# A change to a kernel

A Trainium2 kernel in raw Bass. Each change is traced through the code before it is run; then its result is given, and at the end why.

## The inputs

From the reference program:

~~~python
kernel_name = 'mk_macaron_d1_jaxref_r8_19df3a'
~~~

The reference program's inputs, by name, type and shape:

~~~text
L0_attn_x: float32 [2, 1024, 256]
L0_attn_Wq: float32 [256, 256]
L0_attn_Wk: float32 [256, 256]
L0_attn_Wv: float32 [256, 256]
L0_attn_Wo: float32 [256, 256]
L0_attn_Wg1: float32 [256, 16]
L0_attn_Wg2: float32 [16, 256]
L0_attn_norm_weight: float32 [256]
L0_ffn_gate_weight: float32 [32, 256]
L0_ffn_w1: float32 [32, 128, 256]
L0_ffn_w2: float32 [32, 256, 128]
L0_ffn_w3: float32 [32, 128, 256]
L0_ffn_sw1: float32 [256, 256]
L0_ffn_sw2: float32 [256, 256]
L0_ffn_sw3: float32 [256, 256]
~~~

## The kernel

This version passes the check below. Parts that the changes do not touch are left out, as marked.

~~~python
import numpy as np
import concourse.bass as bass
from concourse import mybir
from contextlib import ExitStack
F32 = mybir.dt.float32
F16 = mybir.dt.float16
I32 = mybir.dt.int32
ALU = mybir.AluOpType
ACT = mybir.ActivationFunctionType
AX = mybir.AxisListType
P = 128
B, N, H = 2, 1024, 256
T = B * N
NT = T // P
KC = H // P
E, I = 32, 128
NG, TOPG, TOPK = 8, 3, 6
EG = E // NG
SI = 256
HEADS, HD = 16, 16
HC = P // HD
CH = N // P
# ... lines 23 to 25 left out
LN_EPS, RMS_EPS = 1e-5, 1e-6
WG = KC * 2 * EG * I
R = 4
TB, KS = 512, SI // P
QKV = 3 * H + HEADS
def constant_layout():
# ... lines 32 to 34 left out
    for name, width in parts:
        where[name] = (at, width)
        at += width
    return where, at
CONST, CONST_W = constant_layout()
def wait(eng, sem, value):
    if not (isinstance(value, int) and value <= 0):
# ... lines 42 to 50 stand in the diff
    def __call__(self, ins):
        self.n, self.k = self.n + 1, self.k + 1
        ins.then_inc(self.sem, 1)
        self.eng.wait_ge(self.sem, self.n)
    def loop(self, turns, steps, body, start=0):
        before = self.n
        with self.eng.Fori(start, start + turns) as it:
            self.n, self.k = it * steps + (before - start * steps), 0
            body(it)
            assert self.k == steps, (self.k, steps)
        self.n = before + turns * steps
def program(nc, x_in, w13_in, w2_in, gate_in, sw13_in, sw2_in, wqkv_in, wg2_in, wo_in, nw_in,
            const_in, out, table, y_table):
    ctx = ExitStack()
    with ctx:
        def sb(name, shape, dt=F32):
            return ctx.enter_context(nc.sbuf_tensor(name, shape, dt))
        def sem(name):
            return ctx.enter_context(nc.semaphore(name))
        bank = [ctx.enter_context(nc.psum_tensor(f"bank{i}", [P, 512], F32)) for i in range(8)]
# ... lines 71 to 76 left out
        def piece(width):
            nonlocal at
            at += width
            return small[:, at - width:at]
# ... lines 81 to 86 stand in the diff
        ident = c("ident")
        s_c, s_small, s_big = sem("s_c"), sem("s_small"), sem("s_big")
        s_x = [sem(f"s_x{q}") for q in range(4)]
        N_SMALL, N_BIG = 7, NG + 1
        def load_all(sp):
            cut = CONST["decay_k"][0]
            sp.dma_start(const[:, 0:cut], const_in[:, 0:cut]).then_inc(s_c, 16)
            xr = x_in.rearrange("(t p) h -> p t h", p=P)
            for q in range(4):
                a, b = q * NT // 4, (q + 1) * NT // 4
                sp.dma_start(x[:, a * H:b * H].rearrange("p (t h) -> p t h", h=H), xr[:, a:b, :]).then_inc(s_x[q], 16)
            sp.dma_start(gate, gate_in).then_inc(s_c, 16)
# ... lines 99 to 136 stand in the diff
                def sem(name):
                    return ctx.enter_context(nc.semaphore(f"{name}_{f}"))
                slots = sb("slots", [P, ST], I32)
                combine = sb("combine", [P, NT * TOPG], I32)
# ... lines 141 to 158 stand in the diff
                    sem(n) for n in ("s_h", "s_hc", "s_g", "s_y", "s_yc", "s_xa"))
                E16, G16, W3 = NT * E, NT * NG, NT * TOPG
                sc, msk, t1, t2, wts, ones = (sb(n, [P, E16]) for n in ("sc", "msk", "t1", "t2", "wts", "ones"))
                top, red, red2 = sb("top", [P, NT * 8]), sb("red", [P, NT]), sb("red2", [P, NT])
# ... lines 163 to 165 left out
                start, end = sb("start", [P, NG]), sb("end", [P, NG])
# ... lines 167 to 170 left out
                s1, s3, gT = (sb(n, [P, KS * TB]) for n in ("s1", "s3", "gT"))
# ... lines 172 to 178 left out
                with nc.Block() as block:
                    @block.sync
                    def _(sp):
                        if f == 0:
                            load_all(sp)
                        for u in range(R):
                            sp.sem_inc(s_st[u], 16)
                        with sp.Fori(0, NT // R) as it:
                            for u in range(R):
# ... lines 188 to 193 stand in the diff
                        for u in range(R):
                            wait(sp, s_st[u], NT // R * 16 + 16)
                        wait(sp, s_wst, 16)
# ... lines 197 to 211 stand in the diff
                            nc.gpsimd.tensor_tensor(gT[:, :], s1[:, :], s3[:, :], ALU.mult).then_inc(s_g, 1)
                            for u in range(4):
                                i = it * 4 + u
                                wait(pool, s_yc, i + 1)
                                nc.gpsimd.tensor_tensor(x[:, i * H:(i + 1) * H], x[:, i * H:(i + 1) * H],
                                                        ys[u % 2][:, :], ALU.add).then_inc(s_xa, 1)
                    @block.scalar
                    def _(act):
                        act.sem_inc(s_xt, 2)
                        with act.Fori(0, NT // R) as it:
                            for u in range(R):
                                i = it * R + u
                                wait(act, s_tr, i + 1 + R)
                                wait(act, s_lg, i + 1)
                                wait(act, s_xnT, i + 1)
                                nc.scalar.copy(xt[u][:, :], bTs[u % 2][:, 0:H]).then_inc(s_xt, 1)
# ... lines 228 to 246 left out
                                outputs(it - 1)
                        outputs(T // TB - 1)
                    @block.vector
# ... lines 250 to 269 stand in the diff
                        nc.vector.tensor_tensor(v3(t1[:, :], E), lg, wide(red[:, :], E), ALU.subtract
                                                ).then_inc(s_d, 1)
                        wait(dve, s_e, 1)
                        ch(nc.vector.tensor_reduce(red[:, :], v3(sc[:, :], E), AX.X, ALU.add))
# ... lines 274 to 345 left out
                        nc.vector.tensor_tensor(v3(wts[:, :], E), v3(wts[:, :], E), wide(red[:, :], E),
                                                ALU.mult).then_inc(s_wt, 1)
# ... lines 348 to 350 left out
                    def _(pe):
                        pe.sem_inc(s_tr, R)
                        pe.sem_inc(s_lg, R)
                        pe.sem_inc(s_idx, 2)
                        wait(pe, s_c, 32)
                        def transpose_tile(i, u):
                            wait(pe, s_xn, i + 1)
                            wait(pe, s_xt, i + 1)
# ... lines 359 to 361 left out
                            last.then_inc(s_tr, 1)
                        def logits(i, u):
                            wait(pe, s_xt, i + 3)
# ... lines 365 to 378 left out
                        def shared_in(it, m):
                            if it == 0 and m == 0:
                                wait(pe, s_xnT, NT + R)
# ... lines 382 to 435 left out
        def experts(f, sem, slots, group):
            with ExitStack() as mem:
                def sb(name, shape, dt=F32):
                    return mem.enter_context(nc.sbuf_tensor(f"{name}_{f}", shape, dt))
                rows = [sb(f"rows{u}", [P, ROW]) for u in range(R)]
                window = [sb(f"window{u}", [P, R], I32) for u in range(2)]
                xt = [sb(f"ext{u}", [P, H]) for u in range(2)]
# ... lines 443 to 446 left out
                s_win, s_go = sem("s_win"), sem("s_go")
                s_rows = [sem(f"s_rows{u}") for u in range(R)]
                s_free = sem("s_free")
                s_xp, s_xt, s_h, s_s, s_g, s_gp, s_gt, s_yp, s_y = (
# ... lines 451 to 454 left out
                with nc.Block() as block:
                    @block.gpsimd
                    def _(pool):
                        with pool.Fori(0, ST // (2 * R)) as it:
                            for w in range(2):
                                nc.gpsimd.tensor_copy(window[w][:, :], slots[:, bass.ds(it * 2 * R + w * R, R)]
                                                      ).then_inc(s_win, 1)
                                wait(pool, s_win, it * 2 + w + 1)
                                for u in range(R):
                                    hold(pool, s_free, it * 2 * R + w * R + u + 1, s_go)
                                    pool.indirect_dma_start(
                                        out=rows[u][:, :], out_offset=None, in_=table,
                                        in_offset=bass.IndirectOffsetOnAxis(ap=window[w][:, u:u + 1], axis=0)
                                    ).then_inc(s_rows[u], 16)
                    @block.tensor
                    def _(pe):
# ... lines 471 to 506 left out
                        def step(t, u, q, mid=True, out=True, ahead=True):
                            up(t, u)
                            if mid:
                                transpose_mid(t - 1, u - 1)
                            if ahead:
                                transpose_in(t + 1, (u + 1) % R, q + (u == R - 1))
                            if out:
                                down(t - 2, u - 2)
# ... lines 515 to 527 left out
                    def _(act):
                        act.sem_inc(s_xt, 1)
                        act.sem_inc(s_y, 1)
                        def copy_in(t, u):
                            wait(act, s_xp, t + 1)
                            wait(act, s_h, t - 1)
                            nc.scalar.copy(xt[u % 2][:, :], bX[:, 0:H]).then_inc(s_xt, 1)
                        def step(t, u, yq, out=True, tile=True, ahead=True):
                            if tile:
                                wait(act, s_h, t + 1)
                                wait(act, s_g, t + 1)
                                nc.scalar.activation(s1[u % 2][:, :], bH1[u % 2][:, :], ACT.Silu).then_inc(s_s, 1)
                            if tile and ahead:
                                copy_in(t + 1, u + 1)
                            if out:
                                wait(act, s_yp, t - 1)
                                wait(act, s_yst[(u - 2) % R], yq * 16 + 16)
                                nc.scalar.copy(y[(u - 2) % R][:, :], bY[:, 0:H]).then_inc(s_y, 1)
                        copy_in(0, 0)
                        for t in range(R):
                            step(t, t, 0, t > 1)
                        with act.Fori(1, ST // R - 1) as it:
                            for u in range(R):
                                step(it * R + u, u, it - (u < 2))
                        for u in range(R):
                            step(ST - R + u, u, ST // R - 1 - (u < 2), ahead=u < R - 1)
                        step(ST, 0, ST // R - 1, tile=False)
                        step(ST + 1, 1, ST // R - 1, tile=False)
                    @block.vector
                    def _(dve):
                        dve.sem_inc(s_g, 2)
                        dve.sem_inc(s_gt, 1)
                        dve.sem_inc(s_free, R)
                        def product(t, u):
# ... lines 562 to 571 left out
                            dve.sem_inc(s_free, 1)
# ... lines 573 to 586 left out
                    def _(sp):
                        for u in range(R):
                            sp.sem_inc(s_yst[u], 16)
                        with sp.Fori(0, ST // R) as it:
                            for u in range(R):
                                wait(sp, s_y, it * R + u + 2)
                                sp.dma_start(y_table[bass.ds((it * R + u) * P, P), :], y[u][:, :]
# ... lines 594 to 604 stand in the diff
                    def _(pool):
                        with pool.Fori(0, NT // 2) as it:
                            for u in range(2):
                                wait(pool, s_add, it * 2 + u + 1)
                                nc.gpsimd.tensor_copy(window[u][:, :], combine[:, bass.ds((it * 2 + u) * TOPG, TOPG)]
                                                      ).then_inc(s_win, 1)
                                hold(pool, s_win, it * 2 + u + 1, s_go)
                                for k in range(TOPG):
                                    pool.indirect_dma_start(
                                        out=rows[u * TOPG + k][:, :], out_offset=None, in_=y_table,
                                        in_offset=bass.IndirectOffsetOnAxis(ap=window[u][:, k:k + 1], axis=0)
                                    ).then_inc(s_rows[u * TOPG + k], 16)
                    @block.vector
                    def _(dve):
                        ch = Chain(dve, sem("b_ch"))
                        dve.sem_inc(s_add, 2)
                        def body(it):
                            for u in range(2):
                                xs = x[:, bass.ds((it * 2 + u) * H, H)]
                                for k in range(TOPG):
                                    wait(dve, s_rows[u * TOPG + k], it * 16 + 16)
# ... lines 626 to 632 stand in the diff
                def pair(name, width, rows=P):
# ... lines 634 to 647 stand in the diff
                                     "oa wo xa").split())
                bXT, bQK, bV, bGate, bTT, bS, bO = bank[0], bank[1], bank[2], bank[3], bank[4], bank[5:7], bank[7]
                def heads(ap):
                    return ap.rearrange("p (h d) -> p h d", d=HD)
                def run(stages, loop):
                    def step(n, b):
                        for stage, ahead in stages:
# ... lines 655 to 664 stand in the diff
                    def _(pe):
                        def loop(first, end, body):
                            with pe.Fori(first, end) as n:
                                body(n)
                        for s, k in ((tx_ok, 2), (proj_ok, 2), (gate_ok, 2), (tt_ok, 2), (o_ok, 2), (ot_ok, 2), (wo_ok, 2)):
                            pe.sem_inc(s, k)
                        def transpose_x(n, b, j):
                            wait(pe, xn_ok, j + 1)
                            wait(pe, xt_ok, j + 1)
                            wait(pe, oa_ok, j + 1)
# ... lines 675 to 677 left out
                        def project(n, b, j):
                            wait(pe, xt_ok, j + 2)
                            wait(pe, qk_ok, j + 2)
                            wait(pe, sig_ok, j + 1)
# ... lines 682 to 692 left out
                        def gate_out(n, b, j):
                            wait(pe, sig_ok, j + 2)
                            wait(pe, sg_ok, j + 1)
# ... lines 696 to 698 left out
                        def transpose_qk(n, b, j):
                            wait(pe, rot_ok, j + 3)
                            wait(pe, qt_ok, j + 1)
# ... lines 702 to 704 left out
                        def scores(n, b, j):
                            wait(pe, qt_ok, j + 2)
# ... lines 707 to 712 left out
                        def output(n, b, j):
                            wait(pe, qd_ok, j + 3)
                            wait(pe, u_ok, j + 2)
# ... lines 716 to 728 left out
                            for k in range(KC):
                                last = nc.tensor.matmul(bO[:, k * P:(k + 1) * P], kd[b][:, k * P:(k + 1) * P],
                                                        v[b][:, k * P:(k + 1) * P], start=True, stop=True)
# ... lines 732 to 757 stand in the diff
                            wait(act, proj_ok, j + 1)
# ... lines 759 to 774 stand in the diff
                            wait(act, qd_ok, j + 1)
                            nc.scalar.copy(qT[b][:, :], bTT[:, 0:H])
                            nc.scalar.copy(kT[b][:, :], bTT[:, H:2 * H])
# ... lines 778 to 782 left out
                            last.then_inc(qt_ok, 1)
                        def copy_ot(n, b, j):
                            wait(act, ot_ok, j + 3)
                            wait(act, wo_ok, j + 1)
                            for k in range(KC):
# ... lines 788 to 801 stand in the diff
                            for a in range(2):
                                o, i = a * HD // 2, (1 - a) * HD // 2
                                s = const[:, bass.ds(n * HD + (CONST["sin"][0] + o), HD // 2)]
# ... lines 805 to 808 left out
                        def decayed_k(n, b, j):
                            wait(pool, rot_ok, j + 3)
                            wait(pool, o_ok, j + 1)
                            nc.gpsimd.tensor_tensor(heads(kd[b][:, :]), heads(rot[b][:, H:2 * H]),
                                                    c("decay_k").unsqueeze(2).broadcast_to([P, HEADS, HD]), ALU.mult
                                                    ).then_inc(kd_ok, 1)
                        def decayed_q(n, b, j):
                            wait(pool, qt_ok, j + 2)
# ... lines 817 to 827 stand in the diff
                        for s, k in ((qk_ok, 2), (rot_ok, 2), (sm_ok, 2), (u_ok, 2), (xa_ok, 3)):
# ... lines 829 to 845 stand in the diff
                            wait(dve, qk_ok, j + 3)
                            cos = const[:, bass.ds(n * HD + CONST["cos"][0], HD)]
                            nc.vector.tensor_tensor(heads(rot[b][:, :]), heads(qk[b][:, :]),
                                                    cos.unsqueeze(1).broadcast_to([P, 2 * HEADS, HD]), ALU.mult
                                                    ).then_inc(cos_ok, 1)
                        def rotate(n, b, j):
                            wait(dve, cos_ok, j + 1)
                            wait(dve, swap_ok, j + 3)
                            nc.vector.tensor_tensor(rot[b][:, :], rot[b][:, :], swap[b][:, :], ALU.add).then_inc(rot_ok, 1)
                        def decay_scores(r):
                            def stage(n, b, j):
# ... lines 857 to 859 left out
                                nc.vector.tensor_tensor(score[b][:, r * 4 * P:(r + 1) * 4 * P], bS[r % 2][:, :],
                                                        c("decay", r * 4 * P, (r + 1) * 4 * P), ALU.mult
                                                        ).then_inc(sm_ok, 1)
                            return stage
# ... lines 864 to 882 stand in the diff
                                                    rs[b][:, :].unsqueeze(2).broadcast_to([P, HEADS, HD]), ALU.mult
                                                    ).then_inc(xg_ok, 1)
                        def add(n, b, j):
                            wait(dve, wo_ok, j + 3)
# ... lines 887 to 905 stand in the diff
    slope = (2.0 ** (-8.0 * (np.arange(HEADS) + 1.0) / HEADS))
    half = HD // 2
    theta = (10000.0 ** (-2.0 * np.arange(half) / HD)).astype(np.float32)
# ... lines 909 to 958 left out
~~~

## The check

Each version is built for the chip and then run in the instruction-level simulator with its race detector on. The run must end, and the outputs must be finite and agree with the reference within bounds. A version can fail by a data race, a semaphore race, a deadlock, NaN or inf, wrong values, a read of memory that it has not written, or a refusal by the build. The simulator fills memory that was never written with NaN and refuses most reads of bytes that still belong to an earlier tile.

## Change 1, to the kernel above

~~~diff
--- before.py
+++ after.py
@@ -42,9 +42,9 @@
         eng.wait_ge(sem, value)
 def last_of(value, most):
     return min(value, most) if isinstance(value, int) else value
-def hold(pool, sem, value, held):
-    wait(pool, sem, value)
-    pool.sem_inc(held, 1)
+def hold(eng, sem, value, held):
+    wait(eng, sem, value)
+    eng.sem_inc(held, 1)
 class Chain:
     def __init__(self, eng, sem):
         self.eng, self.sem, self.n, self.k = eng, sem, 0, 0
@@ -81,6 +81,7 @@
         gate, sw13, sw2 = piece(KC * E), piece(KC * 2 * SI), piece(2 * H)
         wqkv, wo, nw = piece(KC * QKV), piece(KC * H), piece(KC)
         wg2 = sb("wg2", [HEADS, H])
+        half, eps_ln, eps_rms = sb("half", [P, HEADS]), sb("eps_ln", [P, 1]), sb("eps_rms", [P, HEADS])
         def c(name, a=0, b=None):
             o, w = CONST[name]
             return const[:, o + a:o + (w if b is None else b)]
@@ -99,38 +100,21 @@
             for dst, src in ((sw13, sw13_in), (sw2, sw2_in), (wqkv, wqkv_in), (wo, wo_in), (nw, nw_in),
                              (wg2[:, :], wg2_in), (const[:, cut:], const_in[:, cut:])):
                 sp.dma_start(dst, src).then_inc(s_small, 16)
+        def load_experts(sp):
             for g in range(NG):
                 sp.dma_start(w13[:, g * WG:(g + 1) * WG], w13_in[:, g * WG:(g + 1) * WG]).then_inc(s_big, 16)
             sp.dma_start(w2[:, :], w2_in).then_inc(s_big, 16)
-        def norm_steps(dve, ch, st, mv, s_var, s_rstd, first=False):
-            if first:
-                for q in range(4):
-                    wait(dve, s_x[q], 16)
-                    for i in range(q * NT // 4, (q + 1) * NT // 4):
-                        nc.vector.bn_stats(st[:, i * 6:(i + 1) * 6], x[:, i * H:(i + 1) * H]).then_inc(ch.sem, 1)
-            else:
-                with dve.Fori(0, NT // R) as it:
-                    for u in range(R):
-                        nc.vector.bn_stats(st[:, bass.ds(it * R * 6 + u * 6, 6)], x[:, bass.ds(it * R * H + u * H, H)]
-                                           ).then_inc(ch.sem, 1)
-            ch.n += NT
-            wait(dve, ch.sem, ch.n)
-            s3 = st[:, :].rearrange("p (t k) -> p t k", k=6)
-            var, mean, tmp = mv[:, 0:NT], mv[:, NT:2 * NT], mv[:, 3 * NT:4 * NT]
-            ch(nc.vector.tensor_tensor(tmp, s3[:, :, 1], s3[:, :, 4], ALU.subtract))
-            ch(nc.vector.scalar_tensor_tensor(tmp, tmp, 0.25, tmp, ALU.mult, ALU.mult))
-            ch(nc.vector.tensor_tensor(mean, s3[:, :, 1], s3[:, :, 4], ALU.add))
-            ch(nc.vector.tensor_scalar(mean, mean, 0.5, None, ALU.mult))
-            ch(nc.vector.tensor_tensor(var, s3[:, :, 2], s3[:, :, 5], ALU.add))
-            nc.vector.scalar_tensor_tensor(var, var, 1.0 / H, tmp, ALU.mult, ALU.add
-                                           ).then_inc(s_var, 1)
-            wait(dve, s_rstd, 1)
-        def rstd_steps(pool, chp, mv, s_var, s_rstd, half):
-            wait(pool, s_var, 1)
-            chp(nc.gpsimd.tensor_scalar(mv[:, 0:NT], mv[:, 0:NT], LN_EPS, None, ALU.add))
-            nc.gpsimd.tensor_tensor(mv[:, 2 * NT:3 * NT], mv[:, 0:NT], half, ALU.pow
-                                    ).then_inc(s_rstd, 1)
-        def ffn(f):
+        def statistics(dve, ch, i, st, mv, s_var, held):
+            ch(nc.vector.bn_stats(st[:, :], x[:, bass.ds(i * H, H)]))
+            dve.sem_inc(held, 1)
+            nc.vector.bn_aggr(mv[:, :], st[:, :]).then_inc(s_var, 1)
+        def inverse_root(chp, out, value, width, eps, ready):
+            chp(nc.gpsimd.tensor_tensor(out[:, 0:width], value, eps, ALU.add))
+            nc.gpsimd.tensor_tensor(out[:, 0:width], out[:, 0:width], half[:, 0:width], ALU.pow).then_inc(ready, 1)
+        def normalise(out, i, mv, rs):
+            return nc.vector.tensor_scalar(out, x[:, bass.ds(i * H, H)], mv[:, 0:1], rs[:, 0:1],
+                                           ALU.subtract, ALU.mult)
+        def ffn(f, then):
             with ExitStack() as mem:
                 def sb(name, shape, dt=F32):
                     return mem.enter_context(nc.sbuf_tensor(f"{name}_{f}", shape, dt))
@@ -141,18 +125,19 @@
                 group = sb("group", [P, ST], I32)
                 route(f, sem, slots, combine, group)
                 experts(f, sem, slots, group)
-                gather_back(f, sem, combine)
+                then(combine)
         def route(f, sem, slots, combine, group):
             with ExitStack() as mem:
                 def sb(name, shape, dt=F32):
                     return mem.enter_context(nc.sbuf_tensor(f"{name}_{f}", shape, dt))
-                st, mv, half = sb("st", [P, NT * 6]), sb("mv", [P, 4 * NT]), sb("half", [P, NT])
+                st, mv, rs = ([sb(f"{n}{u}", [P, w]) for u in range(R)] for n, w in (("st", 6), ("mv", 2), ("rs", 1)))
                 xn = [sb(f"xn{u}", [P, H]) for u in range(R)]
                 xt = [sb(f"xt{u}", [P, H]) for u in range(R)]
                 xnT = sb("xnT", [P, KC * T])
                 s_var, s_rstd, s_ch, s_chp = sem("s_var"), sem("s_rstd"), sem("s_ch"), sem("s_chp")
                 s_xn, s_tr, s_xt, s_xnT, s_lg = (sem(n) for n in ("s_xn", "s_tr", "s_xt", "s_xnT", "s_lg"))
                 s_st = [sem(f"s_st{u}") for u in range(R)]
+                s_held, s_heldv = sem("s_held"), sem("s_heldv")
                 s_d, s_e, s_wt, s_wst = sem("s_d"), sem("s_e"), sem("s_wt"), sem("s_wst")
                 s_gm, s_pos, s_oh, s_idx = sem("s_gm"), sem("s_pos"), sem("s_oh"), sem("s_idx")
                 s_h, s_hc, s_g, s_y, s_yc, s_xa = (
@@ -188,6 +173,8 @@
                                 wait(sp, s_xn, it * R + u + 1)
                                 sp.dma_start(table[bass.ds((it * R + u) * P, P), 0:H], xn[u][:, :]
                                              ).then_inc(s_st[u], 16)
+                        if f == 0:
+                            load_experts(sp)
                         wait(sp, s_wt, 1)
                         sp.dma_start(table.rearrange("(t p) r -> p t r", p=P)[:, :, H:ROW], v3(wts[:, :], E)
                                      ).then_inc(s_wst, 16)
@@ -197,15 +184,29 @@
                     @block.gpsimd
                     def _(pool):
                         chp = Chain(pool, s_chp)
-                        chp(nc.gpsimd.memset(half[:, :], -0.5))
-                        rstd_steps(pool, chp, mv, s_var, s_rstd, half[:, :])
-                        with pool.Fori(0, NT // R) as it:
+                        if f == 0:
+                            nc.gpsimd.memset(half[:, :], -0.5)
+                            nc.gpsimd.memset(eps_ln[:, :], LN_EPS)
+                            chp(nc.gpsimd.memset(eps_rms[:, :], RMS_EPS))
+                        def rstd(i, u):
+                            wait(pool, s_var, i + 1)
+                            inverse_root(chp, rs[u], mv[u][:, 1:2], 1, eps_ln[:, :], s_rstd)
+                        def keep(i, u):
+                            hold(pool, s_xt, i + 3, s_held)
+                            nc.gpsimd.tensor_copy(
+                                xnT[:, :].rearrange("p (c t) -> p c t", c=KC)[:, :, bass.ds(i * P, P)],
+                                xt[u][:, :].rearrange("p (c t) -> p c t", c=KC)).then_inc(s_xnT, 1)
+                        rstd(0, 0)
+                        rstd(1, 1)
+                        def body(it):
                             for u in range(R):
-                                i = it * R + u
-                                wait(pool, s_xt, i + 3)
-                                nc.gpsimd.tensor_copy(
-                                    xnT[:, :].rearrange("p (c t) -> p c t", c=KC)[:, :, bass.ds(i * P, P)],
-                                    xt[u][:, :].rearrange("p (c t) -> p c t", c=KC)).then_inc(s_xnT, 1)
+                                rstd(it * R + u + 2, (u + 2) % R)
+                                keep(it * R + u, u)
+                        chp.loop(NT // R - 1, R, body)
+                        for u in range(R):
+                            if u + 2 < R:
+                                rstd(NT - R + u + 2, u + 2)
+                            keep(NT - R + u, u)
                         for it in range(T // TB):
                             wait(pool, s_hc, it + 1)
                             wait(pool, s_y, it * 4)
@@ -250,20 +251,34 @@
                     def _(dve):
                         ch = Chain(dve, s_ch)
                         dve.sem_inc(s_xnT, R)
-                        norm_steps(dve, ch, st, mv, s_var, s_rstd, first=(f == 0))
+                        def stats(i, u, q):
+                            if f == 0 and u == 0:
+                                wait(dve, s_x[q], 16)
+                            statistics(dve, ch, i, st[u], mv[u], s_var, s_heldv)
+                        def norm(i, u, q):
+                            wait(dve, s_tr, i + 1)
+                            wait(dve, s_st[u], q * 16 + 16)
+                            wait(dve, s_rstd, i + 1)
+                            normalise(xn[u][:, :], i, mv[u], rs[u]).then_inc(s_xn, 1)
+                        stats(0, 0, 0)
+                        stats(1, 1, 0)
+                        if f == 0:
+                            for q in range(1, NT // R):
+                                wait(dve, s_x[q], 16)
+                        def body(it):
+                            for u in range(R):
+                                statistics(dve, ch, it * R + u + 2, st[(u + 2) % R], mv[(u + 2) % R], s_var, s_heldv)
+                                norm(it * R + u, u, it)
+                        ch.loop(NT // R - 1, R, body)
+                        for u in range(R):
+                            if u + 2 < R:
+                                statistics(dve, ch, NT - R + u + 2, st[u + 2], mv[u + 2], s_var, s_heldv)
+                            norm(NT - R + u, u, NT // R - 1)
                         wait(dve, s_c, 32)
                         nc.vector.tensor_copy(before16[:, :], c("before"))
                         nc.vector.tensor_copy(iota16[:, :], c("iota"))
                         nc.vector.memset(ones16[:, :], 1.0)
                         ch(nc.vector.memset(ones[:, :], 1.0))
-                        with dve.Fori(0, NT // R) as it:
-                            for u in range(R):
-                                i = it * R + u
-                                wait(dve, s_tr, i + 1)
-                                wait(dve, s_st[u], it * 16 + 16)
-                                nc.vector.tensor_scalar(xn[u][:, :], x[:, bass.ds(i * H, H)],
-                                                        mv[:, bass.ds(i + NT, 1)], mv[:, bass.ds(i + 2 * NT, 1)],
-                                                        ALU.subtract, ALU.mult).then_inc(s_xn, 1)
                         wait(dve, s_lg, NT + R)
                         lg = v3(bL[:, 0:E16], E)
                         ch(nc.vector.tensor_reduce(red[:, :], lg, AX.X, ALU.max))
@@ -594,11 +609,14 @@
                                              ).then_inc(s_yst[u], 16)
                         for u in range(R):
                             wait(sp, s_yst[u], ST // R * 16 + 16)
-        def gather_back(f, sem, combine):
+        def gather_back(combine):
+            f = 1
+            def sem(name):
+                return ctx.enter_context(nc.semaphore(name))
             with ExitStack() as mem:
                 rows = [mem.enter_context(nc.sbuf_tensor(f"back{u}_{f}", [P, H], F32)) for u in range(2 * TOPG)]
                 window = [mem.enter_context(nc.sbuf_tensor(f"bwin{u}_{f}", [P, TOPG], I32)) for u in range(2)]
-                s_win, s_go, s_add = sem("b_win"), sem("b_go"), sem("b_add")
+                s_win, s_go, s_add, s_out = sem("b_win"), sem("b_go"), sem("b_add"), sem("s_out")
                 s_rows = [sem(f"b_rows{u}") for u in range(2 * TOPG)]
                 with nc.Block() as block:
                     @block.gpsimd
@@ -626,7 +644,13 @@
                                     ch(nc.vector.tensor_tensor(xs, xs, rows[u * TOPG + k][:, :], ALU.add))
                                 dve.sem_inc(s_add, 1)
                         ch.loop(NT // 2, 2 * TOPG, body)
-        def attention():
+                    @block.sync
+                    def _(sp):
+                        with sp.Fori(0, NT) as i:
+                            wait(sp, s_add, i + 3)
+                            sp.dma_start(out[bass.ds(i * P, P), :], x[:, bass.ds(i * H, H)]).then_inc(s_out, 16)
+                        wait(sp, s_out, NT * 16)
+        def attention(combine):
             with ExitStack() as mem:
                 def sb(name, shape, dt=F32):
                     return mem.enter_context(nc.sbuf_tensor(f"{name}_a", shape, dt))
@@ -634,14 +658,17 @@
                     return [sb(f"{name}{b}", [rows, width]) for b in range(B)]
                 def sem(name):
                     return ctx.enter_context(nc.semaphore(f"a_{name}"))
-                st, mv, half = sb("st", [P, NT * 6]), sb("mv", [P, 4 * NT]), sb("half", [P, NT])
-                xn, xt, sig, v, g1 = pair("xn", H), pair("xt", H), pair("sig", 2 * H), pair("v", H), pair("g1", P, HEADS)
-                sg, qk, swap, rot, kd = pair("sg", H), pair("qk", 2 * H), pair("swap", 2 * H), pair("rot", 2 * H), pair("kd", H)
+                st, mv, rstd, window = pair("st", 6), pair("mv", 2), pair("rstd", 1), [
+                    mem.enter_context(nc.sbuf_tensor(f"awin{b}", [P, TOPG], I32)) for b in range(B)]
+                back = [pair(f"back{k}_", H) for k in range(TOPG)]
+                xn, xt, sig, v, g1 = pair("xn", H), pair("xt", H), sb("sig", [P, 2 * H]), pair("v", H), pair("g1", P, HEADS)
+                xg, qk, swap, rot, kd = pair("xg", H), pair("qk", 2 * H), pair("swap", 2 * H), pair("rot", 2 * H), pair("kd", H)
                 qT, kT, qd, qx = pair("qT", H), pair("kT", H), pair("qd", H), sb("qx", [P, HEADS * P])
                 score, state, outer = pair("score", HEADS * P), pair("state", H), sb("outer", [P, H])
-                sq = sb("sq", [P, H])
-                xg, ms, rs, oT = pair("xg", H), pair("ms", HEADS), pair("rs", HEADS), pair("oT", H)
-                s_var, s_rstd, s_ch, s_chp, held = sem("var"), sem("rstd"), sem("ch"), sem("chp"), sem("held")
+                ms, rs, oT = pair("ms", HEADS), pair("rs", HEADS), pair("oT", H)
+                s_var, s_rstd, s_ch, s_chp, held, heldv = (sem(n) for n in "var rstd ch chp held heldv".split())
+                s_win, s_add = sem("win"), sem("add")
+                s_back = [[sem(f"back{k}{b}") for b in range(B)] for k in range(TOPG)]
                 (xn_ok, tx_ok, xt_ok, proj_ok, sig_ok, gate_ok, sg_ok, qk_ok, cos_ok, swap_ok, rot_ok, kd_ok, tt_ok,
                  qt_ok, qd_ok, sp_ok, sm_ok, o_ok, u_ok, ms_ok, rs_ok, xg_ok, ot_ok, oa_ok, wo_ok, xa_ok) = (
                     sem(n) for n in ("xn tx xt proj sig gate sg qk cos swap rot kd tt qt qd sp sm o u ms rs xg ot "
@@ -655,10 +682,10 @@
                             m, c = n + (b + ahead) // B, (b + ahead) % B
                             if not isinstance(m, int) or 0 <= m < CH:
                                 stage(m, c, m * B + c)
-                    for j in range(-1, B):
+                    for j in range(-3, B):
                         step(j // B, j % B)
-                    loop(1, CH - 1, lambda n: [step(n, b) for b in range(B)])
-                    for j in range((CH - 1) * B, NT + 2):
+                    loop(1, CH - 2, lambda n: [step(n, b) for b in range(B)])
+                    for j in range((CH - 2) * B, NT + 2):
                         step(j // B, j % B)
                 with nc.Block() as block:
                     @block.tensor
@@ -732,26 +759,26 @@
                             last.then_inc(o_ok, 1)
                         def transpose_o(n, b, j):
                             wait(pe, xg_ok, j + 1)
-                            wait(pe, oa_ok, j + 4)
-                            wait(pe, xt_ok, last_of(j + 5, NT + 1))
+                            wait(pe, oa_ok, j + 3)
+                            wait(pe, xt_ok, last_of(j + 4, NT + 1))
                             for k in range(KC):
                                 last = nc.tensor.transpose(bXT[:, k * P:(k + 1) * P], xg[b][:, k * P:(k + 1) * P], ident)
                             last.then_inc(ot_ok, 1)
                         def project_o(n, b, j):
-                            wait(pe, oa_ok, j + 5)
+                            wait(pe, oa_ok, j + 4)
                             wait(pe, sg_ok, last_of(j + 4, NT + 1))
                             for k in range(KC):
                                 last = nc.tensor.matmul(bGate[:, 0:H], oT[b][:, k * P:(k + 1) * P], wo[:, k * H:(k + 1) * H],
                                                         start=(k == 0), stop=(k == KC - 1))
                             last.then_inc(wo_ok, 1)
-                        run([(project, 0), (scores, -1), (transpose_x, 1), (gate_out, 0), (output, -1),
-                             (transpose_qk, 0), (transpose_o, -2), (project_o, -2)], loop)
+                        run([(project, 0), (scores, -1), (transpose_o, -2), (transpose_x, 1), (gate_out, 0),
+                             (output, -1), (transpose_qk, 0), (project_o, -2)], loop)
                     @block.scalar
                     def _(act):
                         def loop(first, end, body):
                             with act.Fori(first, end) as n:
                                 body(n)
-                        for s, k in ((xt_ok, 1), (sig_ok, 1), (sg_ok, 1), (qt_ok, 1), (oa_ok, 4)):
+                        for s, k in ((xt_ok, 1), (sig_ok, 1), (sg_ok, 1), (qt_ok, 1), (oa_ok, 3)):
                             act.sem_inc(s, k)
                         def copy_xt(n, b, j):
                             wait(act, tx_ok, j + 3)
@@ -759,16 +786,16 @@
                             nc.scalar.copy(xt[b][:, :], bXT[:, 0:H]).then_inc(xt_ok, 1)
                         def sigmoid_qk(n, b, j):
                             wait(act, proj_ok, j + 3)
-                            wait(act, qk_ok, j + 1)
+                            wait(act, qk_ok, j + 2)
                             wait(act, o_ok, j + 1)
                             wait(act, gate_ok, j + 1)
-                            nc.scalar.activation(sig[b][:, :], bQK[:, :], ACT.Sigmoid)
+                            nc.scalar.activation(sig[:, :], bQK[:, :], ACT.Sigmoid)
                             nc.scalar.copy(g1[b][:, :], bV[0:HEADS, H:H + P])
                             nc.scalar.copy(v[b][:, :], bV[:, 0:H]).then_inc(sig_ok, 1)
                         def sigmoid_gate(n, b, j):
                             wait(act, gate_ok, j + 3)
-                            wait(act, u_ok, j + 1)
-                            nc.scalar.activation(sg[b][:, :], bGate[:, 0:H], ACT.Sigmoid).then_inc(sg_ok, 1)
+                            wait(act, ot_ok, j + 1)
+                            nc.scalar.activation(xg[b][:, :], bGate[:, 0:H], ACT.Sigmoid).then_inc(sg_ok, 1)
                         def copy_qk(n, b, j):
                             wait(act, tt_ok, j + 3)
                             wait(act, o_ok, j + 1)
@@ -788,14 +815,25 @@
                                 last = nc.scalar.activation(oT[b][:, k * P:(k + 1) * P], bXT[:, k * P:(k + 1) * P],
                                                             ACT.Copy, scale=nw[:, k:k + 1])
                             last.then_inc(oa_ok, 1)
-                        run([(sigmoid_qk, 0), (copy_xt, 1), (sigmoid_gate, 0), (copy_qk, 0), (copy_ot, -2)], loop)
+                        run([(sigmoid_qk, 0), (copy_ot, -2), (copy_xt, 1), (sigmoid_gate, 0), (copy_qk, 0)], loop)
                     @block.gpsimd
                     def _(pool):
                         chp = Chain(pool, s_chp)
                         for s in (swap_ok, kd_ok, qd_ok):
                             pool.sem_inc(s, 2)
-                        chp(nc.gpsimd.memset(half[:, :], -0.5))
-                        rstd_steps(pool, chp, mv, s_var, s_rstd, half[:, :])
+                        def gather_rows(n, b, j):
+                            hold(pool, s_add, j + 1, held)
+                            nc.gpsimd.tensor_copy(window[b][:, :], combine[:, bass.ds((n + b * CH) * TOPG, TOPG)]
+                                                  ).then_inc(s_win, 1)
+                            hold(pool, s_win, j + 1, held)
+                            for k in range(TOPG):
+                                pool.indirect_dma_start(
+                                    out=back[k][b][:, :], out_offset=None, in_=y_table,
+                                    in_offset=bass.IndirectOffsetOnAxis(ap=window[b][:, k:k + 1], axis=0)
+                                ).then_inc(s_back[k][b], 16)
+                        def rstd_x(n, b, j):
+                            wait(pool, s_var, j + 1)
+                            inverse_root(chp, rstd[b], mv[b][:, 1:2], 1, eps_ln[:, :], s_rstd)
                         def swapped(n, b, j):
                             wait(pool, qk_ok, j + 3)
                             hold(pool, rot_ok, j + 1, held)
@@ -817,11 +855,10 @@
                             wait(pool, o_ok, j + 1)
                             nc.gpsimd.tensor_tensor(qd[b][:, :], qT[b][:, :], c("decay_q"), ALU.mult).then_inc(qd_ok, 1)
                         def rms(n, b, j):
-                            hold(pool, ms_ok, j + 1, held)
-                            chp(nc.gpsimd.tensor_scalar(ms[b][:, :], ms[b][:, :], 1.0 / HD, RMS_EPS, ALU.mult, ALU.add))
-                            nc.gpsimd.tensor_tensor(rs[b][:, :], ms[b][:, :], half[:, 0:HEADS], ALU.pow).then_inc(rs_ok, 1)
-                        run([(decayed_q, -1), (swapped, 0), (decayed_k, 0), (rms, -1)],
-                            lambda first, end, body: chp.loop(end - first, B, body, first))
+                            wait(pool, ms_ok, j + 1)
+                            inverse_root(chp, rs[b], ms[b][:, :], HEADS, eps_rms[:, :], rs_ok)
+                        run([(decayed_q, -1), (swapped, 0), (decayed_k, 0), (gather_rows, 3), (rstd_x, 2), (rms, -1)],
+                            lambda first, end, body: chp.loop(end - first, 2 * B, body, first))
                     @block.vector
                     def _(dve):
                         ch = Chain(dve, s_ch)
@@ -829,17 +866,23 @@
                             dve.sem_inc(s, k)
                         for b in range(B):
                             ch(nc.vector.memset(state[b][:, :], 0.0))
-                        norm_steps(dve, ch, st, mv, s_var, s_rstd)
-                        def normalise(n, b, j):
+                        dve.sem_inc(s_add, 2)
+                        def add_rows(n, b, j):
+                            i = n + b * CH
+                            xs = x[:, bass.ds(i * H, H)]
+                            for k in range(TOPG):
+                                wait(dve, s_back[k][b], n * 16 + 16)
+                                ch(nc.vector.tensor_tensor(xs, xs, back[k][b][:, :], ALU.add))
+                            dve.sem_inc(s_add, 1)
+                            statistics(dve, ch, i, st[b], mv[b], s_var, heldv)
+                        def norm(n, b, j):
                             wait(dve, tx_ok, j + 1)
-                            i = n + b * CH
-                            nc.vector.tensor_scalar(xn[b][:, :], x[:, bass.ds(i * H, H)], mv[:, bass.ds(i + NT, 1)],
-                                                    mv[:, bass.ds(i + 2 * NT, 1)], ALU.subtract, ALU.mult
-                                                    ).then_inc(xn_ok, 1)
+                            wait(dve, s_rstd, j + 1)
+                            normalise(xn[b][:, :], n + b * CH, mv[b], rstd[b]).then_inc(xn_ok, 1)
                         def silu(n, b, j):
                             wait(dve, sig_ok, j + 2)
                             wait(dve, swap_ok, j + 1)
-                            nc.vector.tensor_tensor(qk[b][:, :], sig[b][:, :], bQK[:, :], ALU.mult).then_inc(qk_ok, 1)
+                            nc.vector.tensor_tensor(qk[b][:, :], sig[:, :], bQK[:, :], ALU.mult).then_inc(qk_ok, 1)
                         def cosine(n, b, j):
                             wait(dve, tt_ok, j + 1)
                             wait(dve, kd_ok, j + 1)
@@ -864,19 +907,20 @@
                         def gated(n, b, j):
                             wait(dve, o_ok, j + 3)
                             wait(dve, sg_ok, j + 2)
-                            wait(dve, ot_ok, j + 1)
                             nc.vector.tensor_tensor(outer[:, :].rearrange("p (k c) -> p k c", k=KC),
                                                     bO[:, 0:H].rearrange("p (k c) -> p k c", k=KC),
                                                     c("block").unsqueeze(1).broadcast_to([P, KC, P]), ALU.mult)
-                            ch(nc.vector.tensor_tensor(xg[b][:, :], sg[b][:, :], bO[:, H:2 * H], ALU.mult))
+                            ch(nc.vector.tensor_tensor(xg[b][:, :], xg[b][:, :], bO[:, H:2 * H], ALU.mult))
                             for k in range(KC):
                                 s = state[b][:, k * P:(k + 1) * P]
                                 nc.vector.scalar_tensor_tensor(s, s, c("decay_c", k, k + 1), outer[:, k * P:(k + 1) * P],
                                                                ALU.mult, ALU.add).then_inc(s_ch, 1)
                             ch.n, ch.k = ch.n + KC, ch.k + KC
-                            ch(nc.vector.tensor_tensor(sq[:, :], xg[b][:, :], xg[b][:, :], ALU.mult))
+                            wait(dve, s_ch, ch.n)
+                            ch(nc.vector.scalar_tensor_tensor(outer[:, :], xg[b][:, :], 1.0 / HD, xg[b][:, :],
+                                                              ALU.mult, ALU.mult))
                             dve.sem_inc(u_ok, 1)
-                            nc.vector.tensor_reduce(ms[b][:, :], heads(sq[:, :]), AX.X, ALU.add).then_inc(ms_ok, 1)
+                            nc.vector.tensor_reduce(ms[b][:, :], heads(outer[:, :]), AX.X, ALU.add).then_inc(ms_ok, 1)
                         def scale_heads(n, b, j):
                             wait(dve, rs_ok, j + 1)
                             nc.vector.tensor_tensor(heads(xg[b][:, :]), heads(xg[b][:, :]),
@@ -887,19 +931,11 @@
                             xs = x[:, bass.ds((n + b * CH) * H, H)]
                             nc.vector.tensor_tensor(xs, xs, bGate[:, 0:H], ALU.add).then_inc(xa_ok, 1)
                         mask = [decay_scores(r) for r in range(4)]
-                        run([(scale_heads, -2), (normalise, 1), (silu, 0), (mask[0], -1), (cosine, 0), (mask[1], -1),
-                             (mask[2], -1), (rotate, 0), (mask[3], -1), (gated, -1), (add, -2)],
-                            lambda first, end, body: ch.loop(end - first, B * (KC + 2), body, first))
-        ffn(0)
-        attention()
-        ffn(1)
-        with nc.Block() as block:
-            @block.sync
-            def _(sp):
-                s_out = ctx.enter_context(nc.semaphore("s_out"))
-                sp.dma_start(out.rearrange("(t p) h -> p t h", p=P), x[:, :].rearrange("p (t h) -> p t h", h=H)
-                             ).then_inc(s_out, 16)
-                wait(sp, s_out, 16)
+                        run([(scale_heads, -2), (norm, 1), (silu, 0), (mask[0], -1), (cosine, 0), (mask[1], -1),
+                             (mask[2], -1), (rotate, 0), (mask[3], -1), (add_rows, 2), (gated, -1), (add, -2)],
+                            lambda first, end, body: ch.loop(end - first, B * (KC + 2 + TOPG + 1), body, first))
+        ffn(0, attention)
+        ffn(1, gather_back)
 def constants():
     p = np.arange(P)
     head = np.arange(KC)[:, None] * (P // HD) + p[None, :] // HD
~~~

### Trace

1. Hunks in order.
 - `hold` is renamed inside only.
 - `half`, `eps_ln`, `eps_rms` become persistent buffers.
 - The expert weight loads move into `load_experts`.
 - `norm_steps`/`rstd_steps` become per-tile `statistics`, `inverse_root` and `normalise`. `ffn` now calls `then(combine)`.
 - Route: `st`, `mv`, `rs` in R=4 slots, new `s_held`/`s_heldv`; the pool and dve programs are rebuilt around them.
 - `gather_back` is used once and gains an output store on sp with `s_out`.
 - Attention: gathers and adds expert rows (`back`, `window`, `s_add`, `s_win`, `s_back`), uses one `sig`, drops `sg` and `sq`, and reuses `xg` and `outer`.
 - Loop bounds move to -3 and CH-2. `oa_ok` starts at 3, and the PE, ACT, Pool and DVE stage orders change.

2. Route statistics. NT=16, so `ch.loop(3, 4, body)` covers norm tiles 0 to 11 and statistics tiles 2 to 13. The tail adds 14 and 15, and norms 12 to 15. Each `u` makes one `ch` call in `statistics` and one `chp` call in `inverse_root`, which is R per body, so the asserts hold. At f=0, `stats(0,0,0)` takes `s_x[0]`, and q=1..3 are all awaited before the loop reads tile 4 onward.

3. Does Pool deadlock against DVE in route? Pool does rstd 0, 1, then rstd(2), keep(0). DVE does stats 0, 1, 2, then norm(0), which needs `s_rstd` 1. Then PE transposes and ACT copies tile 0, `s_xt` reaches 3, and keep(0) passes. In the middle, rstd(i+2) precedes keep(i), so norm(i+2) never needs keep(i). No cycle.

4. Slot reuse in route. `bn_stats` for tile 4 writes `st[0]`, and norm(0) already waited `s_rstd` 1, which implies the `s_var` of tile 0's `bn_aggr`. `mv[0]` is rewritten by tile 4's `bn_aggr` after a `ch` wait on a DVE instruction later than norm(0). Pool rewrites `rs[0]` only after `s_var` 5. The read-after-write from `bn_stats` to `bn_aggr` has a semaphore wait, as the Trainium skill's vector page requires.

5. Constants for the power. All three memsets happen on Pool at f=0 and the wait is on the third. Each Q7 core takes its own 16 partitions in order and the instruction completes when all eight have, so the third completion covers the first two. Attention and ffn(1) read them in later blocks. Shapes are [P,1] or [P,16] on both inputs, all SBUF, so GpSimd is legal.

6. `mv` meaning: `bn_aggr` gives mean in column 0 and variance in column 1. `inverse_root` takes column 1, `normalise` takes column 0. In RMS, `(xg * 1/HD) * xg` is summed and `eps_rms` added, equal to the old scaling.

7. Attention bounds, CH=8. Step -3 gives gather_rows(0); -2 gives gather_rows(1), add_rows(0), rstd_x(0); -1 gives norm(0). The loop runs n=1..5, steps 2 to 11, with furthest tile 14. The tail step 12 gathers 15; step 13 would be tile 16, m=8, skipped. DVE chain count per step is KC+2 in `gated` plus TOPG+1=4 in `add_rows`; Pool has 2 per step, 2*B per body. Both match.

8. Gather buffers. gather_rows(2) needs `s_add` 3: initial 2 plus add_rows(0), whose three adds were waited. `window[0]` was read by DMAs whose `s_back` that stage waited, at n*16+16 on a semaphore per (k,b). Tile index `n + b*CH` is the same in combine and x. One DMA per semaphore is in flight, so no partial count can mislead.

9. Does the new Pool order hang? At step j Pool needs rotate(j), then add_rows(j+1) of DVE step j-1, then add_rows(j+2) and gated(j-1). DVE's add_rows(j+2) needs gather_rows(j+2) from Pool step j-1, and norm(j+1) needs rstd_x(j+1) from Pool step j-1. All arrows lead backwards.

10. `bXT`. PE step j runs transpose_o(j-2), then transpose_x(j+1). transpose_o(j') waits `xt_ok` j'+4, start 1, so copies through j'+2 are done: exactly the previous transpose_x. Its `oa_ok` j'+3 from 3 gives copy_ot through j'-1. transpose_x(j+1) waits `oa_ok` j+2, so copy_ot(j-2) is done. project_o's `oa_ok` j'+4 gives copy_ot(j'). ACT has the same order: copy_ot(j-2), copy_xt(j+1). At the end, the cap NT+1=17 is the full xt count.

11. `xg` as gate buffer. sigmoid_gate(j) waits `ot_ok` j+1, start 2, so transpose_o(j-2), the last reader of that slot, is finished. `gated` waits `sg_ok` j+2, so its removed `ot_ok` wait is implied. PE issues transpose_o(j-2) before gate_out(j); its input scale_heads(j-2) needs only output(j-2) and Pool step j-1. No cycle with project_o(j-2) waiting `sg_ok` for j.

12. Single `sig`. sigmoid_qk(j) waits `qk_ok` j+2, start 2: silu(j-1) has finished reading. silu(j) waits `sig_ok` j+2, start 1: written.

13. Is `outer` free for reuse? The new `wait(dve, s_ch, ch.n)` completes both state updates before the square overwrites it. The next `gated` overwrites it after scale_heads of the previous tile, whose `rs_ok` implies the `ms_ok` of the reduction. Pool's `rs[b]` write follows `ms_ok`, later than scale_heads(j-2) on DVE. Closed.

14. Final store. sp waits `s_add` i+3 with start 2, so i+1 tiles are complete. For i=15 that is 18, and DVE reaches 18. Total `s_out` is 256=NT*16. Later DVE writes touch other tiles.

15. Space in attention, bytes. Persistent: x 16384, w13 65536, w2 32768, small 14728, wg2 1024, new constants 132, const about 12300, near 142900. Attention: 96+6144+9216+16384+14336+19456+2304=67936. combine, slots and group add roughly 650 if ST is about 56. That is about 211500 against about 208 KiB. The const layout, ST and lines 71 to 76 are left out, so this is an estimate with about 1.3 KB spare. Growth over the old attention is about 1 KB.

16. Semaphores: roughly 7+98+11+40=156, below the 256 on the core, of which some are reserved. `b_` names and `s_out` are made once. `load_experts` after the table loop delays `s_big`, whose waiters are unprinted; nothing printed in route waits on it.

17. Weighing: no printed access is left unordered. The riskiest is the sigmoid written into `xg[b]`, closed by `wait(act, ot_ok, j + 1)`; next is SBUF space, which appears to fit. The forecast is a pass.

Verdict before the run: it passes the check (chance of passing: 80 in 100).

### Result

The version passed the check.

## Why change 1 passed

A near version failed with a data race:

~~~text
RaceCondition: Single-core race (core 0)
WRITE(outer_a) without proper synchronization with prior op READ(outer_a) which is DVE instruction #563, but this WRITE is only synchronized with DVE instructions through #562.
[cut]
~~~

From that version to this one:

~~~diff
--- before.py
+++ after.py
@@ -917,4 +917,5 @@
                                                                ALU.mult, ALU.add).then_inc(s_ch, 1)
                             ch.n, ch.k = ch.n + KC, ch.k + KC
+                            wait(dve, s_ch, ch.n)
                             ch(nc.vector.scalar_tensor_tensor(outer[:, :], xg[b][:, :], 1.0 / HD, xg[b][:, :],
                                                               ALU.mult, ALU.mult))
~~~

The easiest place to break was `outer` in `gated`. The change drops the separate `sq` buffer, so the square now overwrites `outer[:, :]`, which the two `scalar_tensor_tensor` state updates (KC = 2) read just before it. Those updates only do `.then_inc(s_ch, 1)`. The last `ch` before them waits for the `xg` product. The added `wait(dve, s_ch, ch.n)`, placed after `ch.n` has grown by KC, waits for both reads before the overwrite is issued.

The near version differs by that line alone. Its message reports a WRITE of `outer_a` against the READ by DVE instruction #563, with order known only through #562. The message does not name the lines, but the `ch` on the square already waits for the updates before anything later is issued. The added line can therefore newly order only the square, so the WRITE is the square and #563 is a state update.

In the kernel before the change the square went to `sq`, so the square did not overwrite `outer`; only the next `gated` did. The `ch` on the square then waited past both updates.

The rule comes from the message: the checker wants proper synchronization even between two DVE instructions, where the later one writes what the earlier one reads. The Trainium skill's VectorE page says a held-back next op starts only after the pipe empties, and shows stale data only for read-after-write. Whether this overwrite would harm a chip is not run.

The trace in hindsight. Step 13 decided the case: it asks whether `outer` is free and closes it with the added wait, the very line missing from the near version. Step 17 ranks the sigmoid into `xg[b]` as the riskiest access and leaves `outer` out of its ranking, though the near run failed there.

Step 15 rested on left-out lines for the const layout, ST and lines 71 to 76. Its attention sum recounts to 67936 bytes, and the build accepting the kernel settles the space doubt. Step 16 rested on unprinted waiters of `s_big`; the pass settles that they do not hang in the simulator. Its 7+98+11+40 = 156 semaphores recounts correctly.

To carry over. When a scratch buffer is merged into one that earlier instructions of the same Vector engine still read, check that a wait or an explicit drain covers those readers before the overwrite; the checker does not accept program order alone.
